# A change to a kernel

A Trainium2 kernel in raw Bass. Each change is traced through the code before it is run; then its result is given, and at the end why.

## The inputs

The reference program's inputs, by name, type and shape:

~~~text
x: float32 [4, 256, 512]
ctx_4096: float32 [4, 1601, 512]
L0_attn_Wq: float32 [512, 16, 32]
L0_attn_bq: float32 [16, 32]
L0_attn_Wk: float32 [512, 16, 8]
L0_attn_bk: float32 [16, 8]
L0_attn_Wv: float32 [512, 16, 8]
L0_attn_bv: float32 [16, 8]
L0_xattn_Wq: float32 [512, 4096]
L0_xattn_Wk: float32 [512, 1024]
L0_xattn_Wv: float32 [512, 1024]
L0_xattn_Wo: float32 [4096, 512]
L0_xattn_q_norm_w: float32 [128]
L0_xattn_k_norm_w: float32 [128]
L0_ffn_router_weight: float32 [64, 512]
L0_ffn_router_bias: float32 [64]
L0_ffn_expert_bias: float32 [64, 512]
~~~

## The kernel

This version passes the check below. Parts that the changes do not touch are left out, as marked.

~~~python
import collections
from contextlib import ExitStack
import concourse.bass as bass
from concourse import mybir
F32 = mybir.dt.float32
F32R = mybir.dt.float32r
ALU = mybir.AluOpType
ACT = mybir.ActivationFunctionType
AX = mybir.AxisListType
P = 128
def f(ap):
    return ap.bitcast(F32)
def newton_rsqrt(e, nc, x, y0, a, out, step):
    sem, n = step
    e.scalar_tensor_tensor(a, x, -0.5, y0, ALU.mult, ALU.mult).then_inc(sem, 1)
    e.wait_ge(sem, n + 1)
    e.tensor_tensor(a, a, y0, ALU.mult).then_inc(sem, 1)
    e.wait_ge(sem, n + 2)
    return e.scalar_tensor_tensor(out, a, 1.5, y0, ALU.add, ALU.mult)
def layer(nc, x_in, sWq, sbq, sWk, sbk, sWv, sbv, ctx_in, Wq, Wk, Wv, Wo, qw, kw, x1, y_out, Wr, rb, eb, final):
    B, L, E = ctx_in.shape
    S = x1.shape[1]
    HD = P
    KVH = Wk.shape[1] // HD
    GR = Wq.shape[1] // HD // KVH
    C = E // P
    TPB = S // P
    NK = L + S
    NJ = -(-NK // P)
    TAIL = NK - (NJ - 1) * P
    NKP = NJ * P
    QW = 2 * S
    UNITS = B * KVH
    HALVES = 2 * UNITS
    NS = NJ * HALVES
    LAG = 2
    WAIT = NJ + 3
    RING = WAIT + LAG + 1
# ... lines 39 to 41 left out
    ROUTED = (UNITS + 1) * CYCLE - AHEAD + 25
# ... lines 43 to 46 left out
    FULL = [FULL[v // KVH] for v in range(UNITS)]
    SUMMED = [[] for p in range(HALVES - 2)] + [[2, 4, 6, 8, 10, 12], list(range(NJ))]
    ADDED = [NJ * p + j for p in range(HALVES) for j in range(1, NJ) if j not in SUMMED[p]]
    LATE = [p for p in range(HALVES) if len(SUMMED[p]) == NJ]
    ADD_AT = {t: n for n, t in enumerate(ADDED)}
    HALF = [[j for j in range(NJ) if j not in FULL[v]] for v in range(UNITS)]
    HALF_TILES = [NJ * p + j for p in range(HALVES) for j in HALF[p // 2]]
# ... lines 54 to 60 left out
    SELF = B * TPB
# ... lines 62 to 70 left out
    OPENING = {
# ... lines 72 to 89 left out
        -1: [("QT", 0, 0)],
# ... lines 91 to 97 left out
        8: [("QT", 0, 1)],
# ... lines 99 to 103 left out
    at = (UNITS - 7) * CYCLE - AHEAD
    ROUTE[at + 4].append(("load weights", 0))
    ROUTE_PE[at + 19].append(("FR",))
    for b in range(B - 1):
        at = (UNITS - 6 + 2 * b) * CYCLE - AHEAD
# ... lines 109 to 111 left out
        for k, job in ((15, ("FT", b, 0)), (17, ("FT", b, 1)), (19, ("FL", b)), (29, ("FW", b)), (45, ("FM", b, 0)),
                       (47, ("FM", b, 1))):
            ROUTE_PE[at + k].append(job)
    for k, part in ((0, "stats"), (1, "rsqrt"), (1, "apply"), (5, "shift"), (6, "exp"), (6, "softmax"), (6, "top"),
                    (9, "final stats"), (10, "final rsqrt"), (10, "final apply"), (11, "store")):
        ROUTE[ROUTED + k].append((part, B - 1))
    for k, job in ((2, ("FT", B - 1, 0)), (2, ("FT", B - 1, 1)), (4, ("FL", B - 1)), (7, ("FW", B - 1)),
                   (8, ("FM", B - 1, 0)), (8, ("FM", B - 1, 1))):
        ROUTE_PE[ROUTED + k].append(job)
    def fill(s):
        if s < CYCLE_0:
            return OPENING.get(s, [])
        v, c = divmod(s + AHEAD, CYCLE)
        b, h = divmod(v, KVH)
        jobs = []
        if c % 2 == 0:
            jobs.append(("KV", v, c // 2))
        jobs += {
            0: [("KT", v - 1, 3)] if v > 1 else [],
            1: [("Q", v, 0, 0)],
            3: [("Q", v, 0, 1)],
            5: [("X", b + 1, turn(2 * h)), ("MT", 2 * v - 2)],
            7: [("Q", v, 1, 0)],
            9: [("Q", v, 1, 1)],
            10: [("AT", 2 * v - 3)],
            11: [("O", 2 * v - 4, 0)],
            13: [("O", 2 * v - 4, 1)],
            15: [("QT", v, 0)],
            17: [("KT", v, 0)],
            19: [("KT", v, 1)],
            20: [("MT", 2 * v - 1)],
            21: [("O", 2 * v - 3, 0)],
            23: [("O", 2 * v - 3, 1)],
            25: [("AT", 2 * v - 2), ("KT", v, 2)],
            27: [("QT", v, 1)],
            29: [("X", b + 1, turn(2 * h + 1))],
        }.get(c, [])
        if v == UNITS:
            jobs = [x for x in jobs if x[0] != "O" or x[1] != HALVES - 3]
# ... lines 151 to 167 stand in the diff
                     7: ("Wq", 1, 1)}.get(s)
        else:
            v, c = divmod(s + AHEAD, CYCLE)
            chunk = {5: ("Wkv", v + 1, 0), 11: ("Wq", v + 1, 0), 15: ("Wo", v - 2, 1), 19: ("Wq", v + 1, 1),
                     25: ("Wo", v - 1, 0)}.get(c)
        return [chunk] if chunk and 0 <= chunk[1] < KVH else []
    def reused(s):
        v, c = divmod(s + AHEAD, CYCLE)
        chunk = {5: ("Wkv", v + 1, 0), 11: ("Wq", v + 1, 0), 13: ("Wq", v + 1, 1), (7 if v > UNITS else 14): ("Wo", v - 2, 1),
                 (21 if v == UNITS else 24): ("Wo", v - 1, 0)}.get(c)
        return [chunk] if chunk and KVH <= chunk[1] < UNITS else []
# ... lines 179 to 194 left out
    for s in range(WAIT + 4, WAIT + NS):
        p, j = divmod(s - WAIT, NJ)
# ... lines 197 to 217 left out
    ORDER = [x for s in STEPS for x in fill(s)]
    F_JOBS = [x for x in ORDER if x[0] not in ("KV", "Q")]
    F_AT = {x: n for n, x in enumerate(F_JOBS)}
    F_HI = {x: n for n, x in enumerate(x for x in F_JOBS if x[0] in ("X", "KT", "QT"))}
# ... lines 222 to 231 left out
    for s in STEPS:
        for x in fill(s):
# ... lines 234 to 237 left out
    SQ_AT = {x: n for n, (_, x) in enumerate(SQUARED)}
    ROOTS = {("Q", 1): "q", ("K", 1): "a", ("K", 2): "b", ("K", 3): "c"}
    ROOTED = [(s, (ROOTS[x[0], x[2]], x[1])) for s, x in SQUARED if (x[0], x[2]) in ROOTS]
    RT_AT = {x: n for n, (_, x) in enumerate(ROOTED)}
# ... lines 242 to 246 left out
    def pairs(s):
        return [(x[1], x[2] // 2) for x in fill(s) if x[0] == "KV" and (x[2] % 2 or x[2] == NJ - 1)]
    TILES = [(0, n) for n in range(TPB, NJ)] + [(b, turn(n)) for b in range(1, B) for n in range(NJ)]
# ... lines 250 to 252 left out
    LOADS = [(v, j) for v in range(UNITS) for j in range(NJ) if rows_at(v, j) >= TPB]
# ... lines 254 to 266 left out
    for s in STEPS:
        if 0 <= s - WAIT - 1 < NS and summed_tile(s - WAIT - 1):
            BLOCKS.append(s - WAIT - 1)
        BLOCKS += [("acc", x[1]) for x in fill(s + 1) if x[0] == "AT" and SUMMED[x[1]] and x[1] not in LATE]
    BLOCK_AT = {x: n for n, x in enumerate(BLOCKS)}
    with ExitStack() as ctx:
# ... lines 273 to 276 left out
        def sem(name):
            return ctx.enter_context(nc.semaphore(name))
        whd = nc.dram_tensor("weight_halves_scratch", [KVH, len(KINDS), P, 2, 1024], F32, kind="Internal").ap()
        kvd = nc.dram_tensor("kvT_scratch", [B, NJ, P, 2 * E], F32, kind="Internal").ap()
# ... lines 281 to 297 left out
        Wo_hi = sb("Wo_hi", [P, 2, E], F32R)
        Wo_lo = sb("Wo_lo", [P, 2, E], F32R)
# ... lines 300 to 303 left out
        natq = [sb(f"natq{i}", [P, GR, HD]) for i in range(TPB)]
# ... lines 305 to 308 left out
        OT_hi = sb("OT_hi", [P, 2, S], F32R)
        OT_lo = sb("OT_lo", [P, 2, S], F32R)
# ... lines 311 to 315 left out
        f_y = [stage[0][:].rearrange("p (t e) -> p t e", t=TPB)] * (B - 1) + [y[:]]
# ... lines 317 to 345 left out
                    "stat": base[:, 384:384 + 3 * D].rearrange("p (k d) -> p k d", k=3), "bn": base[:, 440:446],
                    "mv": base[:, 446:448], "rs": base[:, 448:453]}
        a_small = [small(row[15]), small(row[16])]
        b_parts = small(b_small[:])
        xrow = sb("xrow", [P, E])
        built = [sb(f"built{i}", [P, 2, C, P], F32R) for i in range(2)]
        ident = sb("ident", [P, P])
        qkw = sb("qkw", [P, 3])
# ... lines 354 to 359 stand in the diff
        rk = sb("rk", [P, 2, 16])
        ss_q = sb("ss_q", [P, 8])
        rq = sb("rq", [P, 8])
        eps = sb("eps", [P, 1])
        nrm = {k: sb(f"nrm_{k}", [P, 4, 8]) for k in ("q", "a", "b", "c")}
        S_ps = [ps(f"S_ps{i}") for i in range(2)]
        OT_ps = ps("OT_ps")
        Mb_ps = ps("Mb_ps")
# ... lines 368 to 449 left out
        s_wo = sem("Wo_halves_loaded")
# ... lines 451 to 458 left out
        s_top = sem("running_max")
        s_p = sem("probabilities")
        s_lo = sem("probabilities_lo")
        s_acc = sem("probabilities_added")
        s_pv = sem("pv_done")
        s_ot = sem("OT_copied")
        s_oh = sem("OT_hi_copied")
# ... lines 466 to 471 stand in the diff
        s_rd = sem("row_reciprocals_stored")
        s_rb = sem("row_reciprocals_spread")
        s_dv = sem("OT_divided")
        s_rs = sem("row_sums")
        s_ff = sem("F_full")
        s_fr = sem("F_free")
        s_fh = sem("F_hi_copied")
# ... lines 479 to 490 left out
        a_ps = [OT_ps[:], Mb_ps[:]]
        block = ctx.enter_context(nc.Block())
        def halves(chunk):
# ... lines 494 to 498 left out
            return [x[:].rearrange("p c n -> p (c n)") for x in (Wo_hi, Wo_lo)]
# ... lines 500 to 515 left out
        HALF_PAIRS = [(v, q) for v in range(UNITS) for q in range(8) if 2 * q in HALF[v]]
        HALF_PAIR_AT = {x: n for n, x in enumerate(HALF_PAIRS)}
        def qk_products(e, qkv, prod, ds):
# ... lines 519 to 521 left out
            return e.tensor_tensor(prod.rearrange("p (d e g) -> p d e g", d=n, e=D),
                                   q.unsqueeze(2).to_broadcast([P, n, D, G]),
                                   k.unsqueeze(1).to_broadcast([P, n, D, G]), ALU.mult)
        def pv_products(e, qkv, prod, sc, ds):
            n = ds.stop - ds.start
            v = qkv[:, 2 * DG:].rearrange("p (e g) -> p g e", g=G)
            return e.tensor_tensor(prod.rearrange("p (d g e) -> p d g e", d=n, g=G),
                                   sc[:, ds].unsqueeze(2).to_broadcast([P, n, G, D]),
                                   v.unsqueeze(1).to_broadcast([P, n, G, D]), ALU.mult)
# ... lines 531 to 535 left out
        def _(e):
# ... lines 537 to 573 left out
            def weights(chunk):
                n = W_AT[chunk]
                kind, v, a = chunk
                h = v % KVH
# ... lines 578 to 595 left out
            def load_halves(chunk):
# ... lines 597 to 603 left out
                else:
                    done = s_wo
                    e.wait_ge(s_ff, F_AT["O", 2 * v + a - 1, 1] + 1)
                e.wait_ge(*halves_stored((kind, v % KVH, a)))
                for i, half in enumerate(halves(chunk)):
                    e.dma_start(f(half), whd[v % KVH, KINDS.index((kind, a)), :, i, :]).then_inc(done, 16)
            def load_rows(b, n):
# ... lines 611 to 615 left out
                if k >= 2:
                    e.wait_ge(s_ff, F_AT["X", *TILES[k - 2]] + 1)
                if b:
                    e.wait_ge(s_ff, F_AT["X", *TILES[k - 1]] + 1)
                e.dma_start(xrow_of(k)[0:rows, :], src).then_inc(s_xr[k % 2], 16)
            def store_tile(b, n):
                k = x_no(b, n)
                src = tile[k % 3] if b == 0 else built[k % 2]
                e.wait_ge(s_fr, F_AT["X", b, n] + 1)
# ... lines 625 to 628 left out
            def load_tile(v, j):
                b = v // KVH
# ... lines 631 to 635 left out
                if v % KVH == 0 or v == 1:
                    stored(b, j)
                e.dma_start(f(tile[n % 3][:]).rearrange("p a c k -> p (a c k)"), kvd[b, j]).then_inc(s_kd[n % 3], 16)
            def load_x(b):
                for t in range(TPB):
                    stored(b, t)
                e.wait_ge(s_qf, 2 * KVH * b)
                for t in range(TPB):
                    e.dma_start(f(xT[:, t]).rearrange("p a c k -> p (a c k)"), kvd[b, t]).then_inc(s_xt, 16)
            def store_reciprocals(p):
                e.wait_ge(s_fr, F_AT["AT", p] + 1)
                e.dma_start(rsd[p % 2].rearrange("(i q) -> i q", q=32), rrow[:]).then_inc(s_rd, 16)
            def spread_reciprocals(p):
# ... lines 649 to 651 left out
                e.dma_start(rb_all[:], rsd[p % 2:p % 2 + 1, :].to_broadcast([P, QW])).then_inc(s_rb, 16)
            def load_router():
# ... lines 654 to 658 left out
                e.dma_start(f_rb, rb.rearrange("(o n) -> o n", o=1).to_broadcast([P, NE])).then_inc(sf_w, 16)
            def load_x2(b):
                if b == 0:
                    e.wait_ge(s_ff, F_AT["FR",] + 1)
# ... lines 663 to 675 left out
            def store_y(b):
                e.wait_ge(s_fr, F_AT["O", 2 * KVH * (b + 1) - 1, 1] + 1)
# ... lines 678 to 684 left out
            for s in STEPS:
                v, c = divmod(s + AHEAD, CYCLE)
                for part, t, _ in SELF_AT[s - 1]:
# ... lines 688 to 691 left out
                for part, t, _ in SELF_AT[s]:
                    if part == "turn" and TPB <= t < SELF - 2:
                        load_self(t + 2)
                if s == WAIT:
                    load_y(0)
                for x in fill(s - 2):
                    if x[0] == "X" and (x[1] or x[2] >= TPB):
                        store_tile(x[1], x[2])
                for x in fill(s):
                    if x[0] == "X" and x[1] == 0 and TPB <= x[2] < NJ - 2:
                        load_rows(0, x[2] + 2)
                for x in fill(s + 4):
                    if x[0] == "X" and x[1] > 0:
                        load_rows(x[1], x[2])
                if c == 22 and 0 <= v < UNITS - 1 and v % KVH == KVH - 1:
                    load_x(v // KVH + 1)
                for x in fill(s + 5):
# ... lines 709 to 718 stand in the diff
                        load_later(t)
                    if part == "store":
                        store_later(t)
                for chunk in splits(s - 2):
                    n = W_AT[chunk] + 2
                    if n < len(CHUNKS):
                        weights(CHUNKS[n])
# ... lines 726 to 728 left out
                for x in fill(s - 2):
                    if x[0] == "O" and x[2] == 1 and (x[1] + 1) % (2 * KVH) == 0:
                        b = x[1] // (2 * KVH)
                        if b + 1 < B:
# ... lines 733 to 741 left out
            e.wait_ge(sf_st, 16 * B)
        @block.gpsimd
        def _(e):
            e.memset(ident[:], 0.0).then_inc(s_id, 1)
            e.wait_ge(s_id, 1)
            e.affine_select(out=ident[:], in_=ident[:], compare_op=ALU.not_equal, fill=1.0, base=0,
# ... lines 748 to 773 left out
            def lo(t):
# ... lines 775 to 782 left out
                e.tensor_tensor(P_lo[n % PB][0:r, :], prob(t)[0:r, :], f(P_hi[n % PB][0:r, :]), ALU.subtract)\
                    .then_inc(s_lo, 1)
            def add(t):
# ... lines 786 to 791 left out
                if j == 1:
                    if p >= 2:
                        e.wait_ge(s_bt, p - 1)
                    e.tensor_tensor(a[:], prob(t - 1)[:], prob(t)[:], ALU.add).then_inc(s_acc, 1)
                    return
                e.wait_ge(s_acc, ADD_AT[t])
                e.tensor_tensor(a[0:r, :], a[0:r, :], prob(t)[0:r, :], ALU.add).then_inc(s_acc, 1)
            def newton(kind, v):
# ... lines 800 to 805 left out
                e.tensor_scalar(ms, ss[:, cols], 1.0 / HD, EPS, ALU.mult, ALU.add).then_inc(s_nw, 1)
                e.wait_ge(s_nw, 5 * n + 1)
                e.tensor_tensor(a, ms, y0, ALU.mult).then_inc(s_nw, 1)
                e.wait_ge(s_nw, 5 * n + 2)
                e.tensor_tensor(a, a, y0, ALU.mult).then_inc(s_nw, 1)
                e.wait_ge(s_nw, 5 * n + 3)
                e.tensor_scalar(a, a, -0.5, 1.5, ALU.mult, ALU.add).then_inc(s_nw, 1)
# ... lines 813 to 818 left out
                e.tensor_tensor(r, a, y0, ALU.mult).then_inc(s_nw, 1)
            def split(chunk):
# ... lines 821 to 823 left out
                if kind == "Wkv":
                    hi, dst = Wkv_hi[v % 2][:], Wkv_lo[v % 2][:]
                    src = stage[n % 2][:].rearrange("p (c n) -> p c n", c=C)
                elif kind == "Wq":
                    hi, dst = Wq_hi[:, 2 * a:2 * a + 2, :], Wq_lo[:, 2 * a:2 * a + 2, :]
                    src = stage[n % 2][:].rearrange("p (c n) -> p c n", c=2)
                else:
                    hi, dst = Wo_hi[:], Wo_lo[:]
                    src = stage[n % 2][:].rearrange("p (c n) -> p c n", c=2)
                e.tensor_tensor(dst, src, f(hi), ALU.subtract).then_inc(s_wl, 1)
            for s in STEPS:
                if 0 <= s - WAIT < NS:
                    lo(s - WAIT)
                    add(s - WAIT)
# ... lines 838 to 841 left out
                for part, t, _ in SELF_AT[s]:
# ... lines 843 to 850 left out
        def _(e):
# ... lines 852 to 857 left out
            def scores(s):
# ... lines 859 to 863 left out
                if half == 0 and j % 4 == 0:
                    e.wait_ge(s_fr, F_AT["KT", v, j // 4] + 1)
                if j == 0:
                    e.wait_ge(s_fr, F_AT["QT", v, half] + 1)
                three(S_ps[s % 2][0:n, :], KT_hi[:, j * P:j * P + n], KT_lo[:, j * P:j * P + n],
                      QT_hi[half][:], QT_lo[half][:], True, True).then_inc(s_st, 1)
            def pv(t):
# ... lines 871 to 878 left out
                if not split_tile(t):
                    e.wait_ge(s_p, t + 1)
                    ins = e.matmul(OT_ps[:], V_full[v % 2][0:r, FULL[v].index(j), :], row[t % RING][0:r, :],
                                   start=first, stop=last)
                else:
                    i, n = HALF[v].index(j), HALF_AT[t]
                    e.wait_ge(s_lo, n + 1)
                    ins = three(OT_ps[:], V_hi[v % 2][0:r, i, :], V_lo[v % 2][0:r, i, :],
                                P_hi[n % PB][0:r, :], P_lo[n % PB][0:r, :], first, last)
                ins.then_inc(s_pv, 1)
            def project(v, j):
                r = rows_of(j)
                if j == 0:
                    if v < KVH:
                        e.wait_ge(s_wl, W_AT["Wkv", v, 0] + 1)
                    else:
                        e.wait_ge(s_wk[v % 2], 32 * ((v - KVH) // 2 + 1))
                    if v >= KVH:
                        e.wait_ge(s_xt, 32 * (v // KVH))
                if v == 0:
                    e.wait_ge(s_fr, F_AT["X", 0, rows_at(0, j)] + 1)
# ... lines 900 to 914 left out
            def queries(v, t, part):
                k = K_AT["Q", v, t]
                if v == 0 and part == 0:
                    e.wait_ge(s_fr, F_AT["X", 0, t] + 1)
                if part == 0:
                    if k >= 2:
                        e.wait_ge(s_kr, k - 1)
                    if v < KVH:
                        e.wait_ge(s_wl, W_AT["Wq", v, 1] + 1)
                    else:
                        e.wait_ge(s_wq, 64 * (v - KVH + 1))
# ... lines 926 to 930 left out
            def take(job):
                n = F_AT[job]
                if n >= 2:
                    e.wait_ge(s_fr, n - 1)
                return F_ps[n % 2][:]
            def build(b, n):
# ... lines 937 to 944 left out
                out = take(("X", b, n))
                for c in range(C):
                    ins = e.transpose(out[:, c * P:c * P + r], src[0:r, c * P:(c + 1) * P], ident[0:r, 0:r])
                ins.then_inc(s_ff, 1)
            def self_turn(t):
# ... lines 950 to 952 left out
                for c in range(C):
                    ins = e.transpose(a_ps[t % 2][:, c * P:(c + 1) * P], a_x[t][:, c * P:(c + 1) * P], ident[:])
# ... lines 955 to 965 left out
            def turn_keys(v, g):
                e.wait_ge(s_kc, pair_no(v, min(2 * g + 1, 7)) + 1)
                out = take(("KT", v, g))
                for k, j in enumerate(GROUPS[g]):
                    r = rows_of(j)
                    ins = e.transpose(out[:, k * P:k * P + r], nat[g % 2][0:r, k, :], ident[0:r, 0:r])
                ins.then_inc(s_ff, 1)
            def turn_queries(v, half):
                e.wait_ge(s_nat, 2 * v + 2)
                out = take(("QT", v, half))
                for g in range(2):
                    for t in range(TPB):
                        at = (2 * g + t) * P
                        ins = e.transpose(out[:, at:at + P], natq[t][:, 2 * half + g, :], ident[:])
                ins.then_inc(s_ff, 1)
            def turn_max(p):
                e.wait_ge(s_top, NJ * (p + 1))
                out = take(("MT", p))
                for i in range(4):
                    ins = e.transpose(out[:, i * P:(i + 1) * P], top[:, i * P:(i + 1) * P], ident[:])
                ins.then_inc(s_ff, 1)
            def spread_max(p):
                e.wait_ge(s_fr, F_AT["MT", p] + 1)
                if p:
                    e.wait_ge(s_d, NJ * p)
                for i in range(4):
                    ins = e.transpose(Mb_ps[:, i * P:(i + 1) * P], nm[:, p % 2, i:i + 1].to_broadcast([P, P]), ident[:])
                ins.then_inc(s_mb, 1)
# ... lines 994 to 1002 stand in the diff
                for c in range(C):
                    ins = e.transpose(out[:, c * NE:(c + 1) * NE], f_wr[:, c * P:(c + 1) * P], ident[0:NE, 0:NE])
                ins.then_inc(s_ff, 1)
            def turn_x2(b, t):
                e.wait_ge(sf_x2, TPB * b + t + 1)
                out = take(("FT", b, t))
                for c in range(C):
                    ins = e.transpose(out[:, c * P:(c + 1) * P], f_y[b][:, t, c * P:(c + 1) * P], ident[:])
                ins.then_inc(s_ff, 1)
            def logits(b):
                e.wait_ge(s_fr, F_AT["FT", b, 1] + 1)
                out = take(("FL", b))
# ... lines 1015 to 1018 left out
                ins.then_inc(s_ff, 1)
            def turn_weights(b):
                e.wait_ge(sf_tk, b + 1)
                out = take(("FW", b))
                for t in range(TPB):
                    ins = e.transpose(out[0:NE, t * P:(t + 1) * P], f_rest[:, t, :], ident[:])
                ins.then_inc(s_ff, 1)
            def mix(b, t):
                e.wait_ge(s_fr, F_AT["FW", b] + 1)
                out = take(("FM", b, t))
                e.matmul(out, f_wT[:, t, :], f_eb, start=True, stop=True).then_inc(s_ff, 1)
            def output(p, t):
                v, half = divmod(p, 2)
                if t == 0:
                    e.wait_ge(s_ol, p + 1)
                    if v < KVH:
                        e.wait_ge(s_wl, W_AT["Wo", v, half] + 1)
                    else:
                        e.wait_ge(s_wo, 32 * (2 * (v - KVH) + half + 1))
                out = take(("O", p, t))
                for g in range(2):
# ... lines 1040 to 1045 stand in the diff
                for part, t, _ in SELF_AT[s]:
                    if part == "project":
                        self_project(t)
                for part, t, _ in SELF_AT[s]:
                    if part == "turn":
                        self_turn(t)
                for x in fill(s):
                    if x[0] == "KV":
# ... lines 1054 to 1060 left out
                    elif x[0] == "QT":
# ... lines 1062 to 1064 left out
                    elif x[0] == "AT":
                        add_blocks(x[1])
                    elif x[0] == "FR":
                        turn_router()
                    elif x[0] == "FT":
                        turn_x2(x[1], x[2])
                    elif x[0] == "FL":
                        logits(x[1])
                    elif x[0] == "FW":
# ... lines 1074 to 1079 stand in the diff
                    pv(s - WAIT - LAG)
                if (s + 1 - WAIT) % NJ == 0 and 0 <= (s + 1 - WAIT) // NJ < HALVES:
                    spread_max((s + 1 - WAIT) // NJ)
        @block.scalar
        def _(e):
            e.dma_start(a_wraw, sWq.rearrange("(c p) d h -> p c (d h)", p=P)).then_inc(sa_w, 16)
            e.dma_start(a_braw, sbq.rearrange("(o d) h -> o (d h)", o=1)).then_inc(sa_w, 16)
            e.dma_start(a_w[:, :, DG:2 * DG], sWk.rearrange("(c p) d g -> p c (d g)", p=P)).then_inc(sa_v, 16)
# ... lines 1088 to 1092 left out
            def self_copy(t):
                e.wait_ge(sa_tr, t + 1)
                e.activation(a_xT[t].rearrange("p c k -> p (c k)"), a_ps[t % 2], ACT.Copy).then_inc(sa_xT, 1)
            def self_copy_qkv(t):
# ... lines 1097 to 1099 left out
                e.activation(a_qkv[t], a_ps[t % 2][:, 0:3 * DG], ACT.Copy).then_inc(sa_qkv, 1)
# ... lines 1101 to 1126 left out
            def copy_scores(s):
# ... lines 1128 to 1147 left out
                if r < P and p in LATE:
                    e.activation(row[s % RING][TAIL // 32 * 32:P, :], row[s % RING][TAIL // 32 * 32:P, :], ACT.Copy,
                                 scale=0.0).then_inc(s_z, 1)
                    e.wait_ge(s_z, LATE.index(p) + 1)
                e.activation(row[s % RING][0:r, :], S_ps[s % 2][0:r, :], ACT.Copy, scale=rk[0:r, v % 2, j:j + 1])\
# ... lines 1153 to 1157 left out
                e.wait_ge(s_d, t + 1)
                if split_tile(t):
                    n = HALF_AT[t]
                    if n >= PB:
                        e.wait_ge(s_pv, HALF_TILES[n - PB] + 1)
                    e.activation(P_hi[n % PB][0:r, :], d, ACT.Exp)
                e.activation(d, d, ACT.Exp).then_inc(s_p, 1)
            def copy_OT(p):
# ... lines 1166 to 1171 stand in the diff
                if p:
                    e.wait_ge(s_ff, F_AT["O", p - 1, 1] + 1)
                e.activation(OT_hi[:].rearrange("p g q -> p (g q)"), OT_n[:], ACT.Copy).then_inc(s_oh, 1)
            def normalise(v, t):
                e.wait_ge(s_nw, 5 * RT_AT["q", v] + 5)
                e.wait_ge(s_kr, K_AT["Q", v, t] + 1)
                for h in range(GR):
                    ins = e.activation(natq[t][:, h, :], natq[t][:, h, :], ACT.Copy, scale=rq[:, 4 * t + h:4 * t + h + 1])
# ... lines 1180 to 1191 left out
            def high(job):
                out = F_ps[F_AT[job] % 2][:]
                e.wait_ge(s_ff, F_AT[job] + 1)
                if job[0] == "X":
                    _, b, n = job
# ... lines 1197 to 1209 left out
                    e.activation(dst, out.rearrange("p (c k) -> p c k", k=P)[:, :, 0:r],
                                 ACT.Copy).then_inc(s_fh, 1)
                elif job[0] == "KT":
                    _, v, g = job
# ... lines 1214 to 1216 left out
                    e.activation(KT_hi[:, 512 * g:512 * g + n], out[:, 0:n], ACT.Copy).then_inc(s_fh, 1)
                else:
                    _, v, half = job
# ... lines 1220 to 1223 left out
                    e.activation(QT_hi[half][:], out, ACT.Copy, scale=qkw[:, 2:3]).then_inc(s_fh, 1)
            def copy_keys(v, q):
# ... lines 1226 to 1230 left out
                if q % 2 == 0:
                    g = q // 2
                    if g >= 2 or v:
                        e.wait_ge(s_ff, F_AT["KT", v if g >= 2 else v - 1, (g - 2) % 4] + 1)
                        e.wait_ge(s_sq, SQ_AT["K", v if g >= 2 else v - 1, (g - 2) % 4] + 1)
                e.activation(nat[q // 2 % 2][0:r, at:at + k, :], src[0:r, 0:k, 0:HD], ACT.Copy).then_inc(s_kc, 1)
                if (v, q) in HALF_PAIR_AT:
# ... lines 1238 to 1240 left out
                    e.activation(V_hi[v % 2][0:r, i:i + k, :], src[0:r, 0:k, HD:2 * HD], ACT.Copy).then_inc(s_vh, 1)
            def squares(what):
# ... lines 1243 to 1245 left out
                if what[0] == "K":
                    _, v, g = what
# ... lines 1248 to 1250 left out
                else:
                    _, v, t = what
# ... lines 1253 to 1255 left out
            def split(chunk):
# ... lines 1257 to 1269 left out
                else:
                    p = 2 * v + a
                    if p:
                        e.wait_ge(s_ff, F_AT["O", p - 1, 1] + 1)
                        e.wait_ge(*halves_stored(("Wo", (p - 1) // 2, (p - 1) % 2)))
                    dst, src = Wo_hi[:], stage[n % 2][:].rearrange("p (c n) -> p c n", c=2)
                e.activation(dst, src, ACT.Copy).then_inc(s_wh, 1)
            for s in STEPS:
                last = s - WAIT - LAG - NJ
                if last >= 0 and last % NJ == 0 and last // NJ < HALVES:
                    copy_OT(last // NJ)
                if 0 <= s - WAIT < NS:
                    exp(s - WAIT)
                for part, t, _ in SELF_AT[s]:
# ... lines 1284 to 1287 left out
                for part, t, _ in SELF_AT[s]:
                    if part == "project":
                        self_copy_qkv(t)
                for part, t, _ in SELF_AT[s]:
# ... lines 1292 to 1295 left out
                if 0 <= s < NS:
# ... lines 1297 to 1301 left out
                for x in fill(s):
                    if x[0] in ("X", "KT", "QT"):
# ... lines 1304 to 1312 left out
                for part, t, _ in LATER[s]:
# ... lines 1314 to 1325 left out
        def _(e):
            e.wait_ge(s_qkw, 32)
            e.scalar_tensor_tensor(qkw[:, 2:3], qkw[:, 0:1], float(HD) ** -0.5, qkw[:, 1:2],
                                   ALU.mult, ALU.mult).then_inc(s_w, 1)
# ... lines 1330 to 1332 left out
            e.reduce_sum(same[:], ident[:].rearrange("p (i a) -> p a i", a=32), AX.X).then_inc(s_same, 1)
            e.wait_ge(sa_w, 32)
            e.reduce_sum(a_w[:, :, 0:DG], a_wraw.rearrange("p c (n r) -> p c n r", r=REP), AX.X).then_inc(sa_wr, 1)
            e.reduce_sum(a_bias[:, 0:DG], a_braw.rearrange("p (n r) -> p n r", r=REP), AX.X).then_inc(sa_wr, 1)
# ... lines 1337 to 1339 left out
            def self_qk_sum(t, i):
# ... lines 1341 to 1344 left out
                e.reduce_sum(a_small[t]["sc"][:, piece(i)],
                             a_piece(t, i).rearrange("p (d e g) -> p d e g", d=DQ, e=D), AX.X).then_inc(sa_sc[t], 1)
            def self_max(t):
                sc, stat = a_small[t]["sc"], a_small[t]["stat"]
                e.wait_ge(sa_sc[t], 4)
                e.reduce_max(stat[:, 0, :], sc, AX.X).then_inc(sa_mx, 1)
                e.wait_ge(sa_mx, t + 1)
                e.tensor_tensor(sc, sc, stat[:, 0, :].unsqueeze(2).to_broadcast([P, D, D]), ALU.subtract)\
                    .then_inc(sa_sh, 1)
            def self_normalise(t):
                sc, stat = a_small[t]["sc"], a_small[t]["stat"]
                e.wait_ge(sa_ex, t + 1)
                e.reduce_sum(stat[:, 1, :], sc, AX.X).then_inc(sa_su, 1)
                e.wait_ge(sa_su, t + 1)
                e.reciprocal(stat[:, 2, :], stat[:, 1, :]).then_inc(sa_ri, 1)
                e.wait_ge(sa_ri, t + 1)
                e.tensor_tensor(sc, sc, stat[:, 2, :].unsqueeze(2).to_broadcast([P, D, D]), ALU.mult)\
# ... lines 1362 to 1364 left out
            def self_pv_sum(t, i):
# ... lines 1366 to 1369 left out
                e.reduce_sum(a_small[t]["o"][:, DQ * G * i:DQ * G * (i + 1)],
                             a_piece(t, i).rearrange("p (n e) -> p n e", e=D), AX.X).then_inc(sa_o[t], 1)
            def self_residual(t):
# ... lines 1373 to 1375 left out
                e.tensor_tensor(h, h, o.unsqueeze(2).to_broadcast([P, DG, REP]), ALU.add).then_inc(sa_h, 1)
# ... lines 1377 to 1381 left out
                e.tensor_scalar(rs[:, 0:1], mv[:, 1:2], 1e-5, None, ALU.add).then_inc(sa_va, 1)
            def self_layernorm(t):
# ... lines 1384 to 1387 left out
                e.tensor_scalar(a_x[t], a_x[t], mv[:, 0:1], rs[:, 4:5], ALU.subtract, ALU.mult)\
                    .then_inc(sa_x1, 1)
            def later(part, t, i):
                k = t - TPB
                sc, o, stat, bn, mv, rs = (b_parts[x] for x in ("sc", "o", "stat", "bn", "mv", "rs"))
                if part == "qk sum":
                    e.wait_ge(sb_p, 8 * k + i + 1)
                    e.reduce_sum(sc[:, piece(i)], b_prod[:].rearrange("p (d e g) -> p d e g", d=DQ, e=D), AX.X)\
                        .then_inc(sb_r, 1)
                elif part == "max":
                    e.wait_ge(sb_r, 8 * k + 4)
                    e.reduce_max(stat[:, 0, :], sc, AX.X).then_inc(sb_mx, 1)
                    e.wait_ge(sb_mx, k + 1)
                    e.tensor_tensor(sc, sc, stat[:, 0, :].unsqueeze(2).to_broadcast([P, D, D]), ALU.subtract)\
                        .then_inc(sb_sh, 1)
                elif part == "normalise":
                    e.wait_ge(sb_ex, k + 1)
                    e.reduce_sum(stat[:, 1, :], sc, AX.X).then_inc(sb_su, 1)
                    e.wait_ge(sb_su, k + 1)
                    e.reciprocal(stat[:, 2, :], stat[:, 1, :]).then_inc(sb_ri, 1)
                    e.wait_ge(sb_ri, k + 1)
                    e.tensor_tensor(sc, sc, stat[:, 2, :].unsqueeze(2).to_broadcast([P, D, D]), ALU.mult)\
                        .then_inc(sb_pr, 1)
                elif part == "pv sum":
                    e.wait_ge(sb_p, 8 * k + 4 + i + 1)
                    e.reduce_sum(o[:, DQ * G * i:DQ * G * (i + 1)], b_prod[:].rearrange("p (n e) -> p n e", e=D), AX.X)\
                        .then_inc(sb_r, 1)
                elif part == "residual":
                    h = b_x[:].rearrange("p (n r) -> p n r", r=REP)
                    e.wait_ge(sb_r, 8 * k + 8)
                    e.tensor_tensor(h, h, o.unsqueeze(2).to_broadcast([P, DG, REP]), ALU.add).then_inc(sb_h, 1)
                elif part == "variance":
# ... lines 1420 to 1424 left out
                    e.tensor_scalar(rs[:, 0:1], mv[:, 1:2], 1e-5, None, ALU.add).then_inc(sb_va, 1)
# ... lines 1426 to 1429 left out
                elif part == "layernorm":
                    e.wait_ge(sb_nw, 3 * k + 3)
                    e.tensor_scalar(b_x[:], b_x[:], mv[:, 0:1], rs[:, 4:5], ALU.subtract, ALU.mult).then_inc(sb_x1, 1)
# ... lines 1433 to 1447 left out
            def shift(t):
# ... lines 1449 to 1454 left out
                e.tensor_tensor(d, d, Mb_ps[0:r, :], ALU.add).then_inc(s_d, 1)
            def raise_max(s):
# ... lines 1457 to 1462 left out
                if j == 0:
                    if p:
                        e.wait_ge(s_ff, F_AT["MT", p - 1] + 1)
                    e.tensor_scalar(a, src, k, None, ALU.mult).then_inc(s_top, 1)
                    return
                e.wait_ge(s_top, s)
                e.scalar_tensor_tensor(a, src, k, a, ALU.mult, ALU.max).then_inc(s_top, 1)
            def sum_squares(what):
                no = SQ_AT[what]
                e.wait_ge(s_sq, no + 1)
                if what[0] == "K":
                    _, v, g = what
                    k = len(GROUPS[g])
                    e.reduce_sum(ss_k[:, v % 2, 4 * g:4 * g + k], sq[:, 0:k, :], AX.X).then_inc(s_ss, 1)
                else:
                    _, v, t = what
                    e.reduce_sum(ss_q[:, 4 * t:4 * t + 4], sq[:], AX.X).then_inc(s_ss, 1)
                    if v:
                        e.wait_ge(s_ff, F_AT["QT", v - 1, 1] + 1)
                    e.tensor_copy(natq[t][:].rearrange("p h d -> p (h d)"), K_ps[K_AT["Q", v, t] % 2][:])\
                        .then_inc(s_kr, 1)
            def low_values(v, q):
# ... lines 1485 to 1487 left out
                if (v, q) in HALF_PAIR_AT:
                    e.wait_ge(s_vh, HALF_PAIR_AT[v, q] + 1)
                    at = slice(HALF[v].index(js[0]), HALF[v].index(js[0]) + k)
                    e.tensor_tensor(V_lo[v % 2][0:r, at, :], src[0:r, 0:k, HD:2 * HD], f(V_hi[v % 2][0:r, at, :]),
                                    ALU.subtract).then_inc(s_kr, 1)
# ... lines 1493 to 1498 left out
            def drain(job):
                out = F_ps[F_AT[job] % 2][:]
                if job[0] in ("X", "KT", "QT"):
                    e.wait_ge(s_fh, F_HI[job] + 1)
                else:
                    e.wait_ge(s_ff, F_AT[job] + 1)
                if job[0] == "X":
                    _, b, n = job
                    r = rows_of(n)
                    if b == 0 and n < TPB:
                        hi, dst = xT[:, n, 0], xT[:, n, 1]
                    else:
                        k = x_no(b, n)
                        to = tile[k % 3] if b == 0 else built[k % 2]
                        hi, dst = to[:, 0, :, 0:r], to[:, 1, :, 0:r]
                    e.tensor_tensor(dst, out.rearrange("p (c k) -> p c k", k=P)[:, :, 0:r], f(hi),
                                    ALU.subtract).then_inc(s_fr, 1)
                elif job[0] == "KT":
                    _, v, g = job
                    n = sum(rows_of(j) for j in GROUPS[g])
                    at = slice(512 * g, 512 * g + n)
                    e.tensor_tensor(KT_lo[:, at], out[:, 0:n], f(KT_hi[:, at]), ALU.subtract)\
                        .then_inc(s_fr, 1)
                elif job[0] == "QT":
                    _, v, half = job
                    e.scalar_tensor_tensor(QT_lo[half][:], out, qkw[:, 2:3], f(QT_hi[half][:]), ALU.mult, ALU.subtract)\
                        .then_inc(s_fr, 1)
# ... lines 1526 to 1531 stand in the diff
                        e.wait_ge(s_rd, 16 * p)
                    e.reciprocal(rrow[:], out[0:16, 0:32]).then_inc(s_fr, 1)
                elif job[0] == "FR":
                    e.tensor_copy(f_wrT, out[:, 0:C * NE].rearrange("p (c n) -> p c n", c=C)).then_inc(s_fr, 1)
                elif job[0] == "FT":
                    e.tensor_copy(f_xT[:, job[2]], out.rearrange("p (c k) -> p c k", k=P)).then_inc(s_fr, 1)
                elif job[0] == "FL":
                    e.tensor_tensor(f_ex, out[:, 0:TPB * NE].rearrange("p (t n) -> p t n", t=TPB),
                                    f_rb.unsqueeze(1).to_broadcast([P, TPB, NE]), ALU.add).then_inc(s_fr, 1)
                elif job[0] == "FW":
                    e.tensor_copy(f_wT, out[0:NE, 0:TPB * P].rearrange("n (t p) -> n t p", t=TPB)).then_inc(s_fr, 1)
                elif job[0] == "FM":
                    _, b, t = job
                    e.wait_ge(sf_ts, 2 * b + 2)
                    e.scalar_tensor_tensor(f_y[b][:, t, :], f_y[b][:, t, :], f_soft[:, 3, t:t + 1], out, ALU.mult, ALU.add)\
                        .then_inc(s_fr, 1)
                else:
                    _, p, t = job
                    if t == 0 and p % (2 * KVH) == 0:
                        e.wait_ge(s_yd, 32 * (p // (2 * KVH)) + 16)
                    e.tensor_tensor(y[:, t, :], y[:, t, :], out, ALU.add).then_inc(s_fr, 1)
# ... lines 1553 to 1563 stand in the diff
                    e.bn_aggr(f_mv[:, t, :], f_bn[:, t, :]).then_inc(sf_ag, 1)
                e.wait_ge(sf_ag, TPB * (n + 1))
                e.tensor_scalar(f_rs[:, 0, :], f_mv[:, :, 1], 1e-5, None, ALU.add).then_inc(sf_va, 1)
            def x2_apply(b, n):
                e.wait_ge(sf_y0, n + 1)
                newton_rsqrt(e, nc, f_rs[:, 0, :], f_rs[:, 2, :], f_rs[:, 3, :], f_rs[:, 4, :], (sf_nw, 3 * n))\
                    .then_inc(sf_nw, 1)
                e.wait_ge(sf_nw, 3 * n + 3)
                for t in range(TPB):
                    e.tensor_scalar(f_y[b][:, t, :], f_y[b][:, t, :], f_mv[:, t, 0:1], f_rs[:, 4, t:t + 1],
                                    ALU.subtract, ALU.mult).then_inc(sf_ou if n % 2 else sf_x2, 1)
            def router_shift(b):
                e.wait_ge(s_fr, F_AT["FL", b] + 1)
                e.reduce_max(f_soft[:, 0, :], f_ex, AX.X).then_inc(sf_mm, 1)
                e.wait_ge(sf_mm, b + 1)
                e.tensor_tensor(f_ex, f_ex, f_soft[:, 0, :].unsqueeze(2).to_broadcast([P, TPB, NE]), ALU.subtract)\
                    .then_inc(sf_sh, 1)
            def router_softmax(b):
                e.wait_ge(sf_ex, b + 1)
                e.reduce_sum(f_soft[:, 1, :], f_ex, AX.X).then_inc(sf_su, 1)
                e.wait_ge(sf_su, b + 1)
                e.reciprocal(f_soft[:, 2, :], f_soft[:, 1, :]).then_inc(sf_ri, 1)
                e.wait_ge(sf_ri, b + 1)
                e.tensor_tensor(f_ex, f_ex, f_soft[:, 2, :].unsqueeze(2).to_broadcast([P, TPB, NE]), ALU.mult)\
                    .then_inc(sf_pr, 1)
            def router_top(b):
# ... lines 1590 to 1595 left out
                e.reduce_sum(f_soft[:, 3, :], f_top, AX.X).then_inc(sf_ts, 1)
                e.wait_ge(sf_re, TPB * (b + 1))
                e.tensor_tensor(f_rest, f_ex, f_rest, ALU.subtract).then_inc(sf_tk, 1)
                e.wait_ge(sf_ts, 2 * b + 1)
                e.tensor_scalar(f_soft[:, 3, :], f_soft[:, 3, :], 1.0, None, ALU.add).then_inc(sf_ts, 1)
            def sum_tile(t):
                p, j = divmod(t, NJ)
                e.wait_ge(s_p, t + 1)
                e.tensor_reduce(blocks_of(p)[:, SUMMED[p].index(j), :], prob(t).rearrange("p (j a) -> p j a", a=32), AX.X,
                                ALU.add, apply_transpose=True).then_inc(s_bs, 1)
            def sum_blocks(p):
                if p >= 2:
                    e.wait_ge(s_ff, F_AT["AT", p - 2] + 1)
                added = acc[p % 2][:].rearrange("p (j a) -> p j a", a=32)
                if not SUMMED[p]:
                    e.wait_ge(s_acc, ADD_AT[NJ * p + NJ - 1] + 1)
                    e.tensor_reduce(sums[:, p % 2, :], added, AX.X, ALU.add, apply_transpose=True).then_inc(s_bt, 1)
                    return
                n = len(SUMMED[p])
                if p in LATE:
                    e.wait_ge(s_bs, BLOCK_AT[NJ * p + NJ - 1] + 1)
                else:
                    e.wait_ge(s_acc, ADD_AT[NJ * p + NJ - 1] + 1)
                    e.tensor_reduce(blocks_of(p)[:, n, :], added, AX.X, ALU.add, apply_transpose=True).then_inc(s_bs, 1)
                    e.wait_ge(s_bs, BLOCK_AT["acc", p] + 1)
                    n += 1
                e.reduce_sum(sums[:, p % 2, :], blocks_of(p)[:, 0:n, :].rearrange("p k j -> p j k"), AX.X).then_inc(s_bt, 1)
            def divide(p):
                e.wait_ge(s_rb, 16 * (p + 1))
                e.wait_ge(s_ot, p + 1)
                e.tensor_tensor(OT_n[:], OT_n[:], rb_all[:], ALU.mult).then_inc(s_dv, 1)
            def OT_low(p):
# ... lines 1628 to 1633 stand in the diff
                if 0 <= s - WAIT < NS:
                    shift(s - WAIT)
                if 0 <= s - 1 < NS:
                    raise_max(s - 1)
                for what in squared(s - 1):
                    sum_squares(what)
                for x in fill(s - 1):
                    if x[0] not in ("KV", "Q"):
                        drain(x)
                for v, q in pairs(s - 1):
# ... lines 1644 to 1649 stand in the diff
                    if x[0] == "AT":
                        sum_blocks(x[1])
                for p in divided(s):
                    divide(p)
                for part, t, i in LATER[s]:
                    later(part, t, i)
                for part, b in ROUTE[s]:
                    if part == "stats":
# ... lines 1658 to 1670 left out
def decoder_layer(nc, x, ctx_4096, sWq, sbq, sWk, sbk, sWv, sbv, xWq, xWk, xWv, xWo, xqw, xkw,
                  Wr, rb, eb, out):
    x1 = nc.dram_tensor("x1_scratch", x.shape, F32, kind="Internal").ap()
# ... lines 1674 to 1693 left out
~~~

## The check

Each version is built for the chip and then run in the instruction-level simulator with its race detector on. The run must end, and the outputs must be finite and agree with the reference within bounds. A version can fail by a data race, a semaphore race, a deadlock, NaN or inf, wrong values, a read of memory that it has not written, or a refusal by the build. The simulator fills memory that was never written with NaN and refuses most reads of bytes that still belong to an earlier tile. The race detector takes semaphore waits and drains, with what follows from them, as order. Queue order serves between TensorE's matmuls and transposes, except in the row-tile case below; on another engine it does not order a compute instruction's write after an earlier compute instruction's read, whatever the distance. It also counts as data races, when nothing orders them, two engines on one PSUM bank and 32-partition quadrant, reads included; two matmuls from different row tiles of one tiling mode into one bank and quadrant; and two Pool instructions in which different Q7 cores both read or both write the same 16 partitions, the cores being counted from each operand's start partition. A wait on an engine's compute instruction covers its earlier compute instructions. Most reads of SBUF or PSUM bytes last written under another tensor's name are refused, padding included.

## Change 1, to the kernel above

~~~diff
--- before.py
+++ after.py
@@ -151,17 +151,19 @@
             jobs += {19: [("O", HALVES - 3, 0)], 20: [("O", HALVES - 3, 1)]}.get(c, [])
         if v == UNITS + 1:
             jobs = [x for x in jobs if x[0] != "O" or x[1] != HALVES - 2]
-            jobs += {5: [("O", HALVES - 2, 0)], 6: [("O", HALVES - 2, 1)]}.get(c, [])
+            jobs = [x for x in jobs if x[0] != "O" or x[1] != HALVES - 1]
+            jobs += {5: [("O", HALVES - 2, 0)], 6: [("O", HALVES - 2, 1)], 11: [("OL", 0, 0)], 12: [("OL", 1, 0)],
+                     13: [("OL", 0, 1)], 14: [("OL", 1, 1)]}.get(c, [])
         jobs += ROUTE_PE.get(s, [])
         def real(job):
             if job[0] == "X":
                 return job[1] < B and job[2] < NJ
-            if job[0] in ("FR", "FT", "FL", "FW", "FM"):
+            if job[0] in ("FR", "FT", "FL", "FW", "FM", "OL"):
                 return True
             return 0 <= job[1] < (HALVES if job[0] in ("O", "MT", "AT") else UNITS)
         return [x for x in jobs if real(x)]
     def divided(s):
-        return [x[1] for x in fill(s - 6) if x[0] == "AT"]
+        return [x[1] for x in fill(s - 6) if x[0] == "AT" and x[1] not in LATE]
     def splits(s):
         if s < CYCLE_0:
             chunk = {-19: ("Wkv", 0, 0), -12: ("Wq", 0, 0), -11: ("Wq", 0, 1), 1: ("Wkv", 1, 0), 4: ("Wq", 1, 0),
@@ -354,6 +356,10 @@
         nm = sb("nm", [P, 2, 4])
         sums = sb("block_totals", [P, 2, 16])
         same = sb("same_in_block", [P, 32])
+        same_rows = natq[0][:, 0, :]
+        chosen = natq[1][:, 0, 0:4]
+        picked = natq[1][:, 1, 0:16].rearrange("p (i j) -> p i j", i=4)
+        last_rinv = natq[1][:, 2, 0:8].rearrange("p (k i) -> p k i", k=2)
         rrow = sb("rrow", [16, 32])
         rb_all = sb("rinv_spread", [P, QW])
         ss_k = sb("ss_k", [P, 2, 16])
@@ -466,6 +472,10 @@
         s_ol = sem("OT_lo_copied")
         s_mb = sem("negated_max_spread")
         s_same = sem("same_in_block")
+        s_rows = sem("same_in_block_by_rows")
+        s_pick = sem("last_totals_picked")
+        s_lh = sem("last_output_high")
+        s_ll = sem("last_output_low")
         s_z = sem("last_tile_rows_zeroed")
         s_bs = sem("block_sums")
         s_bt = sem("block_totals")
@@ -709,10 +719,10 @@
                     if x[0] == "KV" and x[1] and x[2] >= TPB:
                         load_tile(x[1], x[2])
                 for x in fill(s - 1):
-                    if x[0] == "AT":
+                    if x[0] == "AT" and x[1] not in LATE:
                         store_reciprocals(x[1])
                 for x in fill(s - 3):
-                    if x[0] == "AT":
+                    if x[0] == "AT" and x[1] not in LATE:
                         spread_reciprocals(x[1])
                 for part, t, _ in LATER[s]:
                     if part == "load":
@@ -994,9 +1004,14 @@
             def add_blocks(p):
                 if p == 0:
                     e.wait_ge(s_same, 1)
+                if p in LATE:
+                    e.wait_ge(s_rows, 2)
                 e.wait_ge(s_bt, p + 1)
                 out = take(("AT", p))
-                e.matmul(out[0:16, 0:32], sums[:, p % 2, :], same[:], start=True, stop=True).then_inc(s_ff, 1)
+                if p in LATE:
+                    e.matmul(out[:, 0:16], same_rows, sums[:, p % 2, :], start=True, stop=True).then_inc(s_ff, 1)
+                    return
+                e.matmul(out[0:16, 0:32], sums[:, p % 2, :], same[:, 0:32], start=True, stop=True).then_inc(s_ff, 1)
             def turn_router():
                 e.wait_ge(sf_w, 48)
                 out = take(("FR",))
@@ -1040,6 +1055,18 @@
                     ins = three(out, OT_hi[:, g, t * P:(t + 1) * P], OT_lo[:, g, t * P:(t + 1) * P],
                                 Wo_hi[:, g, :], Wo_lo[:, g, :], g == 0, g == 1)
                 ins.then_inc(s_ff, 1)
+            def last_output(t, g):
+                if t == 0:
+                    e.wait_ge(s_lh, g + 1)
+                if t == 0 and g == 0:
+                    e.wait_ge(s_wo, 32 * (2 * (UNITS - 1 - KVH) + 2))
+                out = take(("OL", t, g))
+                hi, lo = OT_hi[:, g, t * P:(t + 1) * P], OT_lo[:, g, t * P:(t + 1) * P]
+                e.matmul(out, hi, Wo_hi[:, g, :], start=True, stop=False)
+                e.matmul(out, hi, Wo_lo[:, g, :], start=False, stop=False)
+                if t == 0:
+                    e.wait_ge(s_ll, g + 1)
+                e.matmul(out, lo, Wo_hi[:, g, :], start=False, stop=True).then_inc(s_ff, 1)
             for s in STEPS:
                 if 0 <= s < NS:
                     scores(s)
@@ -1074,6 +1101,8 @@
                         turn_weights(x[1])
                     elif x[0] == "FM":
                         mix(x[1], x[2])
+                    elif x[0] == "OL":
+                        last_output(x[1], x[2])
                     else:
                         output(x[1], x[2])
                 if 0 <= s - WAIT - LAG < NS:
@@ -1166,6 +1195,11 @@
                 e.wait_ge(s_pv, NJ * (p + 1))
                 if p:
                     e.wait_ge(s_ol, p)
+                if p in LATE:
+                    e.wait_ge(s_ff, F_AT["O", p - 1, 1] + 1)
+                    for g in range(2):
+                        e.activation(OT_hi[:, g, :], OT_ps[:, g * S:(g + 1) * S], ACT.Copy).then_inc(s_lh, 1)
+                    return
                 e.activation(OT_n[:], OT_ps[:], ACT.Copy).then_inc(s_ot, 1)
             def OT_high(p):
                 e.wait_ge(s_dv, p + 1)
@@ -1526,6 +1560,19 @@
                 elif job[0] == "MT":
                     e.tensor_reduce(nm[:, job[1] % 2, :], out.rearrange("p (i k) -> p i k", k=P), AX.X, ALU.max,
                                     negate=True).then_inc(s_fr, 1)
+                elif job[0] == "AT" and job[1] in LATE:
+                    e.wait_ge(s_rows, 2)
+                    e.tensor_tensor(picked, out[:, 0:16].rearrange("p (i j) -> p i j", i=4),
+                                    chosen.unsqueeze(1).to_broadcast([P, 4, 4]), ALU.mult).then_inc(s_fr, 1)
+                    e.wait_ge(s_fr, F_AT[job] + 1)
+                    e.reduce_sum(last_rinv[:, 0, :], picked, AX.X).then_inc(s_pick, 1)
+                    e.wait_ge(s_pick, 1)
+                    e.reciprocal(last_rinv[:, 1, :], last_rinv[:, 0, :]).then_inc(s_pick, 1)
+                elif job[0] == "OL":
+                    _, t, g = job
+                    e.wait_ge(s_pick, 2)
+                    e.scalar_tensor_tensor(y[:, t, :], out, last_rinv[:, 1, 2 * g + t:2 * g + t + 1], y[:, t, :],
+                                           ALU.mult, ALU.add).then_inc(s_fr, 1)
                 elif job[0] == "AT":
                     p = job[1]
                     if p:
@@ -1553,11 +1600,11 @@
             def x2_stats(b, n):
                 if n % 2 == 0 and b < B - 1:
                     e.wait_ge(sf_ld, 16 * (b + 1))
-                elif n % 2 == 0:
-                    e.wait_ge(s_fr, F_AT["O", HALVES - 1, 1] + 1)
-                else:
-                    e.wait_ge(s_fr, F_AT["FM", b, 1] + 1)
                 for t in range(TPB):
+                    if n % 2 == 0 and b == B - 1:
+                        e.wait_ge(s_fr, F_AT["OL", t, 1] + 1)
+                    elif n % 2:
+                        e.wait_ge(s_fr, F_AT["FM", b, t] + 1)
                     e.bn_stats(f_bn[:, t, :], f_y[b][:, t, :]).then_inc(sf_bn, 1)
                 e.wait_ge(sf_bn, TPB * (n + 1))
                 for t in range(TPB):
@@ -1628,6 +1675,16 @@
                 e.wait_ge(s_oh, p + 1)
                 e.tensor_tensor(OT_lo[:].rearrange("p g q -> p (g q)"), OT_n[:],
                                 f(OT_hi[:]).rearrange("p g q -> p (g q)"), ALU.subtract).then_inc(s_ol, 1)
+            def last_blocks():
+                e.wait_ge(s_ff, F_AT["QT", UNITS - 1, 1] + 1)
+                e.tensor_copy(same_rows.rearrange("p (i a) -> p i a", a=32), same[:].unsqueeze(1).to_broadcast([P, 4, 32]))\
+                    .then_inc(s_rows, 1)
+                e.reduce_sum(chosen, ident[:].rearrange("p (i a) -> p i a", a=32), AX.X).then_inc(s_rows, 1)
+            def last_low():
+                for g in range(2):
+                    e.wait_ge(s_lh, g + 1)
+                    e.tensor_tensor(OT_lo[:, g, :], OT_ps[:, g * S:(g + 1) * S], f(OT_hi[:, g, :]), ALU.subtract)\
+                        .then_inc(s_ll, 1)
             for s in STEPS:
                 for part, t, i in SELF_AT[s]:
                     opening_self(part, t, i)
@@ -1644,6 +1701,10 @@
                     low_values(v, q)
                 for p in divided(s - 2):
                     OT_low(p)
+                if s == NS:
+                    last_blocks()
+                if s == NS + WAIT + LAG:
+                    last_low()
                 if 0 <= s - WAIT - 1 < NS and summed_tile(s - WAIT - 1):
                     sum_tile(s - WAIT - 1)
                 for x in fill(s + 1):
~~~

### Trace

1. Hunks in order.
- fill: at v == UNITS+1 the jobs ("O", HALVES-1, *) go; four "OL" jobs come at c = 11..14; `divided` skips LATE.
- New views `same_rows` (natq[0]), `chosen`, `picked`, `last_rinv` (natq[1]).
- Semaphores s_rows, s_pick, s_lh, s_ll.
- Sync: no reciprocal store or spread for LATE.
- `add_blocks`: LATE matmul into out[:, 0:16].
- `last_output`: three matmuls per OL job into F_ps; dispatch added.
- `copy_OT`: LATE copies OT_ps into OT_hi by halves, s_lh.
- `drain`: LATE AT (picked, s_fr, s_pick) and OL (y).
- `x2_stats`: per-t waits on s_fr.
- `last_blocks`, `last_low` (OT_ps, OT_lo, s_ll), called at s == NS and NS+WAIT+LAG.

2. Constants. `min(2 * g + 1, 7)` and `range(8)` give 8 pairs; ctx_4096 is a name only. KV jobs at even c up to 28 or beyond, two halves per cycle: NJ = 15, CYCLE = 30, WAIT = 18. `2 * g + t` with four transposes gives TPB = 2, S = 256, QW = 512. SUMMED has length NJ only for the last entry, so LATE = [HALVES-1], called p below. OT_ps is 512 fp32 columns: 2 KiB, one bank.

3. Timing. Step of (v, c) is 30v + c - AHEAD. ("MT", 2v-1) at c = 20 needs scores up to s = 30v-1 and precedes spread_max at s+1-18 = 15(2v-1), s = 30v+2. So 20-AHEAD lies in about 0..2: AHEAD is 18 to 20. NS = 30·UNITS. copy_OT(p) runs at `last = 15p`, s = 15p+15+20 = NS+20. last_low also runs at NS+20. ("AT", 2v-3) at v = UNITS+1, c = 10 is s = NS+40-AHEAD, about NS+20..22; OL follows at the next four steps.

4. OT_ps between ScalarE and VectorE. ScalarE issues
`e.activation(OT_hi[:, g, :], OT_ps[:, g * S:(g + 1) * S], ACT.Copy).then_inc(s_lh, 1)` for g = 0, 1.
g = 0 reads columns 0..255 and sets s_lh = 1; g = 1 reads columns 256..511 and sets s_lh = 2.
VectorE in last_low: g = 0 has `e.wait_ge(s_lh, g + 1)`, that is s_lh >= 1, then reads `OT_ps[:, 0:256]` on 128 partitions.
Question: does anything order that VectorE read against the ScalarE read for g = 1? The ScalarE copy has no wait between g = 0 and g = 1, so it does not follow VectorE. For VectorE to follow it, VectorE needs s_lh >= 2 or a wait on later ScalarE work before this point. VectorE instructions earlier in step NS+20: shift (s-WAIT = NS+2, off), raise_max (off), drains of fill(s-1), OT_low of divided(s-2). Those drains wait on s_ff for jobs issued at step NS+19; no printed PE job at that step waits on s_lh, which only last_output does, at later steps. OT_low(p-1) waits on s_oh for p-1, and copy_OT(p) itself waits `s_ol >= p`, so that OT_high precedes copy_OT(p) on ScalarE. No printed wait reaches the second copy.
Both column ranges lie in the one 2 KiB bank, on all four quadrants. The Trainium skill, PSUM — Partial Sum Buffer, states that two engines on one bank and quadrant collide, reads against reads and disjoint columns included, and the check counts this as a data race. The VectorE read of g = 0 and the ScalarE read of g = 1 are unordered on every schedule. The declaration helper `ps` is left out, but the whole of OT_ps takes one matmul output in `pv`, which confines it to one bank. Finding: a PSUM bank conflict.

5. Does something fail earlier? last_blocks at s = NS waits `s_ff >= F_AT["QT", UNITS-1, 1] + 1`. That QT is at v = UNITS-1, c = 27, s = NS-3-AHEAD, long issued: no cycle. It covers the PE transposes reading natq. ScalarE's normalise of natq precedes them through `s_nat`. VectorE's own earlier tensor_copy into natq precedes normalise by `s_kr`. The write is ordered behind all earlier users. `same` was written by VectorE at the start; PE waited s_same at p = 0, and the s_ff wait follows that in PE order, closing the read. `ident` is covered the same way. Views stay under the natq names, so no foreign-name read arises.

6. Operands. same_rows [128,128] fp32 as lhsT, sums[:, p%2, :] [128,16] as rhs, output [128,16] with start=True: legal shape and dtype, as natq and sums are plain F32. The drain's tensor_tensor has one PSUM input. The OL scalar_tensor_tensor has one PSUM input, with scalar and y both from partition 0. The OT_hi write is F32R from ScalarE, as in OT_high; OL matmuls use F32R on both sides with 512 output columns. Nothing printed points to refusal. Four more semaphores; the total cannot be formed.

7. Values. out[m, j] sums sums[k, j] over k with k ≡ m mod 32, giving the total for query 32j + m%32. picked[m, i, jj] keeps jj = m//32, so last_rinv[m, 0, i] is the total of query 128i + m. Column index of OT is g·256 + t·128 + m, i = 2g+t, matching `2 * g + t`. The arithmetic agrees.

8. s_fr counting. The LATE AT drain increments s_fr once; each OL drain once. F_AT stays aligned. s_pick goes 1, 2, each awaited. picked's reader waits s_fr; closed.

9. OL on y. Drains OL(0,0), (1,0), (0,1), (1,1) are jobs n..n+3. y[:,0] is written by n and read by n+2; the PE `take` for n+2 waits `s_fr >= n+1`, and the drain waits s_ff for n+2, so the order is carried. Against O(p-1, t) the gap exceeds two jobs likewise.

10. OT_hi and OT_lo reuse. copy_OT waits `s_ff >= F_AT["O", p-1, 1] + 1`; that job is at c = 6, s = NS+36-AHEAD, before NS+20, so no cycle. last_low writes OT_lo behind s_lh, which follows that wait. PE reads lo after s_ll; t = 1 follows t = 0 of the same g in queue order. Wo: s_wo wait equals the old formula with v = UNITS-1, half = 1.

11. Removed waits. `store_y` names F_AT["O", 2·KVH·(b+1)-1, 1], which for b = B-1 no longer exists; the printed caller has `if b + 1 < B`, and the rest of that block is left out. `load_halves` names O up to p-1 only. Nothing else waits on s_ot, s_rd or s_rb at p once divided skips it. x2_stats waits for OL at c = 13, 14, while stats run at c = 25; the FM waits per t are sufficient.

12. Weighing. Build legality, counts, values and the natq reuse close on printed lines. The one open fault is step 4: `e.wait_ge(s_lh, g + 1)` lets VectorE read OT_ps while ScalarE's second copy reads the same bank, and it is present on every schedule. The run is expected to stop there with a data race.

Verdict before the run: it fails with a data race (chance of passing: 7 in 100).

### Result

The version failed with a data race.

~~~text
PsumBankConflict: PSUM bank conflict (core 0): DVE READ(OT_ps) and the earlier Activation READ(OT_ps) both use PSUM bank 2, partitions 0-31, and nothing orders them: the earlier instruction is Activation instruction #4202 and engine DVE is only synchronized with Activation instructions through #4201.
Prior Instruction I-38650 : ACT Activation out=[dt.float32r@OT_hi_set+256:[[512, 128], [1, 256]]] in=[dt.float32@OT_ps_set+256:[[512, 128], [1, 256]], 0, 1, 0] func=ActivationFunctionType.Copy  update:S[last_output_high]++1
Current Instruction I-46822 : DVE TensorTensor wait:S[last_output_high]>=1 out=[dt.float32r@OT_lo_set:[[512, 128], [1, 256]]] in=[dt.float32@OT_ps_set:[[512, 128], [1, 256]], dt.float32@OT_hi_set:[[512, 128], [1, 256]]] op=AluOpType.subtract  update:S[last_output_low]++1
~~~

## Trying a fix

Step 4 found this fault. The "earlier" Activation read, #4202, is `copy_OT`'s g = 1 copy from `OT_ps_set+256`; the DVE subtract waits only `last_output_high` >= 1, reaching #4201. Both use bank 2. A repair must put both copies before `last_low`'s first read.

~~~diff
--- before.py
+++ after.py
@@ -1682,6 +1682,6 @@
                 e.reduce_sum(chosen, ident[:].rearrange("p (i a) -> p i a", a=32), AX.X).then_inc(s_rows, 1)
             def last_low():
+                e.wait_ge(s_lh, 2)
                 for g in range(2):
-                    e.wait_ge(s_lh, g + 1)
                     e.tensor_tensor(OT_lo[:, g, :], OT_ps[:, g * S:(g + 1) * S], f(OT_hi[:, g, :]), ALU.subtract)\
                         .then_inc(s_ll, 1)
~~~

With `e.wait_ge(s_lh, 2)` ahead of the loop, both ScalarE reads of `OT_ps` end before VectorE touches the bank. The two copies wait on nothing from `last_low`, so no cycle arises, and no count changes. TensorE may still start on the first half at `s_lh` >= 1, since it reads only `OT_hi` there. The remaining risk is a second fault that the first one hid, likely in left-out aliases of `natq`. Chance of passing: 86 in 100.

The patched version passed the check.

The run confirms that one wait for both copies is enough for the simulator; the patched version was not run on a chip. It cures the fault, giving up only the overlap of the first subtract with the second copy, which was the conflict itself. Making the second copy wait for `s_ll` >= 1 would also order the reads, so a repair need not put both copies before the first read of `last_low`, as the try says it must; that was not run. In the forecast, "reads only `OT_hi` there" omits `Wo_hi` and `Wo_lo`.

## Why change 1 failed

The deciding rule comes from the check and from the Trainium skill, PSUM — Partial Sum Buffer: two engines may not use one bank and quadrant at once, even for reads of disjoint columns. Before the change, the printed code emptied `OT_ps` through ScalarE alone, and `OT_low` read `OT_n`. By that page a run on a chip could go wrong too (not run): an overlap raises `PSUM_COLLISION`, and colliding readers mostly get wrong data.

The trace in hindsight. Step 4 decided it, and the run agrees with it. Steps 2 and 3 inferred NJ = 15, CYCLE = 30 and AHEAD from printed uses; the values of CYCLE and AHEAD are not printed. Step 5 relied on the unprinted increment of `s_nat`, step 6 on the unprinted default dtype of `sb`, and step 11 on the unprinted callers of `store_y` and `OT_high`. The patched version differs only in this wait and passes, so in the simulator no fault hides behind those doubts, and the outputs bear out the arithmetic of step 7; the values of CYCLE and AHEAD stay inferred. The trace named no second fault.

To carry over. When two engines read or write a PSUM tile in column pieces with a per-piece semaphore, check whether the pieces share one 2 KiB bank and quadrant. If they do, the second engine's first access must wait for the first engine's last access to that bank and quadrant, unless other waits keep the two engines' accesses apart.
